# Graph attention, GCN, hypergraph and multi-head attention layers over graph groups

A Trainium2 kernel in raw Bass, and a series of changes to it. Each change is traced through the code, then its result is given.

The kernel processes groups of four graphs through three stages, A, B and C, and in turn `t` works on group `t` of A, `t - 1` of B and `t - 2` of C. `run` gives PE, ScalarE, VectorE, GpSimd and the SP queue the same `SCHEDULE`, and each takes the steps it has; three turns are unrolled, the middle ones form a hardware loop and the last are unrolled again. A setup phase combines weights with matmuls and splits each weight named in `PARTED` into a `high` copy (ScalarE) and a `rest` difference (VectorE). All matmuls go to the eight PSUM banks of `ps`, from which ScalarE and VectorE read them. Only semaphores order the engines, with wait values computed from the group number.

## The inputs

The reference program's inputs, by name, type and shape:

~~~text
x: float32 [64, 128, 256]
adj: float32 [64, 128, 128]
L0_gnn_Wq_w: float32 [256, 256]
L0_gnn_Wq_b: float32 [256]
L0_gnn_Wk_w: float32 [256, 256]
L0_gnn_Wk_b: float32 [256]
L0_gnn_Wv_w: float32 [256, 256]
L0_gnn_Wv_b: float32 [256]
L1_gnn_W1: float32 [256, 256]
L1_gnn_b1: float32 [256]
L1_gnn_W2: float32 [256, 256]
L1_gnn_b2: float32 [256]
L1_gnn_W3: float32 [256, 256]
L1_gnn_b3: float32 [256]
L2_gnn_W1: float32 [512, 256]
L2_gnn_b1: float32 [512]
L2_gnn_gamma: float32 [512]
L2_gnn_beta: float32 [512]
L2_gnn_W2: float32 [256, 512]
L2_gnn_b2: float32 [256]
L3_gnn_Wq: float32 [256, 256]
L3_gnn_bq: float32 [256]
L3_gnn_Wk: float32 [256, 256]
L3_gnn_bk: float32 [256]
L3_gnn_Wv: float32 [256, 256]
L3_gnn_bv: float32 [256]
L3_gnn_Wo: float32 [256, 256]
L3_gnn_bo: float32 [256]
~~~

## The kernel

This version passes the check below. Parts that the changes do not touch are left out, as marked.

~~~python
from contextlib import ExitStack
import concourse.bass as bass
from concourse import mybir
F32 = mybir.dt.float32
F32R = mybir.dt.float32r
ALU = mybir.AluOpType
ACT = mybir.ActivationFunctionType
AX = mybir.AxisListType
P = 128
D = 256
C = D // P
GB = 4
N4 = GB * P
HID = 512
HC = HID // P
HEADS = 8
DH = D // HEADS
JR = P // DH
EPS = 1e-5
ATT = 2.0 * DH ** -0.5
BIASES = [("bq0", C, 1), ("bk0", C, 1), ("b1", C, 1), ("b2", C, 1), ("bup", HC, 1), ("gamma", HC, 1), ("beta", HC, 1),
          ("bqk3", 2 * C, 1), ("bv3", C, 1)]
SETUP = [("Wq0", C, D), ("Wk0", C, D), ("Wv0T", C, D + 2), ("WdownT", HC, D + 2)]
IN_PR = [("W1", C, D), ("W2", C, D)]
IN_QKT = [("WupT", C, HID), ("Wqk3T", C, 2 * D)]
IN_UPT = [("W3", C, D), ("Wv3T", C, D), ("WoT", C, D)]
WEIGHTS = BIASES + SETUP + IN_PR + IN_QKT + IN_UPT
def width(weights):
    return sum(c * n for _, c, n in weights)
ROWS = ["bv0", "b3", "bdown", "bo3"]
SCHEDULE = [
    ("A", "att_t"), ("B", "gcn_3a0"), ("C", "mha_xt"), ("B", "gcn_3a1"), ("C", "x2_bias"), ("B", "x1_stats"),
    ("B", "x1_norm"), ("A", "incidence"), ("C", "mha_qk"), ("A", "att_scores"), ("C", "mha_scores0"), ("A", "att_v"),
    ("C", "mha_max0"), ("A", "att_exp"), ("C", "mha_exp0a"), ("C", "mha_exp0b"), ("C", "mha_max1"), ("C", "mha_scores1"),
    ("C", "mha_v0"), ("C", "mha_v1"), ("A", "att_turn"), ("C", "mha_div0"), ("C", "mha_max2"), ("C", "mha_exp1a"),
    ("B", "hyper_x"), ("C", "mha_exp1b"), ("B", "x1_twice"), ("C", "mha_exp2a"), ("A", "att_out"), ("B", "hyper_rest"),
    ("A", "att_res1"), ("C", "mha_div1"), ("A", "x0_stats"), ("C", "mha_max3"), ("A", "x0_norm"), ("B", "hyper_up"),
    ("B", "up_out0"), ("B", "up_out1"), ("C", "mha_exp2b"), ("A", "gram"), ("A", "degrees"), ("C", "mha_turn0"),
    ("C", "mha_turn1"), ("A", "gram_scale"), ("A", "gcn_ax"), ("C", "mha_div2"), ("C", "mha_ctx0"),
    ("B", "up_high"), ("B", "up_rest0"), ("C", "mha_exp3a"), ("A", "gcn_1"), ("C", "mha_exp3b"), ("C", "mha_div3"),
    ("C", "mha_wo0"), ("C", "mha_turn2"), ("B", "up_rest1"), ("A", "gcn_2s0"), ("A", "gcn_2s1"), ("C", "mha_turn3"),
    ("B", "squares"), ("B", "square_sum"), ("A", "gcn_2a"), ("C", "mha_ctx1"), ("B", "hyper_down0"), ("A", "x0_bias"),
    ("A", "x_split"), ("C", "mha_wo1"), ("C", "x3_stats0"), ("B", "hyper_down1"), ("C", "x3_stats1"), ("A", "x_rest"),
    ("A", "gcn_3s0"), ("B", "hyper_out"), ("B", "x2_stats"), ("C", "x3_norm0"), ("C", "x3_norm1"), ("B", "x2_norm"),
    ("A", "gcn_3s1"), ("A", "gram_turn"),
]
PARTED = ["att", "Wv0T", "W1", "W2", "W3", "WupT", "WdownT", "Wqk3T", "Wv3T", "WoT"]
def build(nc, A):
    NG = A["x"].shape[0]
    ctx = ExitStack()
    with ctx:
        def sb(name, shape, dtype=F32):
            return ctx.enter_context(nc.sbuf_tensor(name, shape, dtype))
        def sem(name):
            return ctx.enter_context(nc.semaphore(name))
        ps = ctx.enter_context(nc.psum_tensor("ps", [P, 8, 512], F32))
# ... lines 57 to 134 left out
        qk_done = sem("qk_done"); qk_ready = sem("qk_ready"); v3_done = sem("v3_done"); v3_ready = sem("v3_ready")
        s3h_done = sem("mha_scores_done"); masked_ready = sem("masked_ready"); mx_step = sem("mx_step")
        mx_ready = sem("mx_ready"); exp_ready = sem("exp_ready"); den_step = sem("den_step"); pr_ready = sem("pr_ready")
        prT_done = sem("prT_done"); prT_act = sem("prT_even_ready"); prT_dve = sem("prT_odd_ready")
        ctx_done = sem("ctx_done"); ctx_ready = sem("ctx_ready"); x2b_ready = sem("x2b_ready")
        wo_done = sem("wo_done"); res3_ready = sem("res3_ready"); x3_ready = sem("x3_ready")
        block = ctx.enter_context(nc.Block())
        def run(eng, steps, last_in_loop=NG - 1):
            def turn(t):
                for stage, name in SCHEDULE:
                    back = "ABC".index(stage)
                    if name in steps and not (isinstance(t, int) and not 0 <= t - back < NG):
                        steps[name](t - back)
            for t in range(3):
                turn(t)
            with eng.Fori(3, last_in_loop + 1) as t:
                turn(t)
            for t in range(last_in_loop + 1, NG + 2):
                turn(t)
        def ahead(n, k, g):
            return n * (min(g + k, NG - 1) + 1) if isinstance(g, int) else n * (g + k + 1)
        def att_bank(b):
            return (b + 2) % 4
        def turn_bank(b):
            return 4 if b in (0, 3) else 6
        def first(g):
            return isinstance(g, int) and g == 0
        def final(g):
            return isinstance(g, int) and g == NG - 1
        @block.sync
        def _(sp):
# ... lines 166 to 173 left out
            sp.dma_start(adjTA[:], A["adjT"][0]).then_inc(adjTA_in, 16)
            sp.dma_start(upT_flat[:, 0:width(IN_UPT)], A["weights"][:, at[n_b + n_s + n_p + n_q]:at[-1]]).then_inc(weights_in, 16)
            sp.dma_start(pr_flat[:, width(SETUP):width(SETUP + IN_PR)], A["weights"][:, at[n_b + n_s]:at[n_b + n_s + n_p]]).then_inc(weights_in, 16)
            sp.dma_start(qkT_flat, A["weights"][:, at[n_b + n_s + n_p]:at[n_b + n_s + n_p + n_q]]).then_inc(weights_in, 16)
            sp.dma_start(adjB[:], A["adj"][0]).then_inc(adjB_in, 16)
            def next_xT(g):
                if not final(g):
                    sp.wait_ge(s0_done, g + 1)
                    sp.dma_start(xT[:], A["xT"][g + 1]).then_inc(xT_in, 16)
            def next_adjA(g):
                if not final(g):
                    sp.wait_ge(p0_ready, GB * g + GB)
                    sp.dma_start(adjA[:], A["adj"][g + 1]).then_inc(adjA_in, 16)
            def next_x(g):
                if not final(g):
                    sp.wait_ge(res0_ready, GB * g + GB)
                    sp.dma_start(x[:], A["x"][g + 1]).then_inc(x_in, 16)
            def next_adjTA(g):
                if not final(g):
                    sp.wait_ge(gcn_done, 2 * g + 2)
                    sp.wait_ge(inc_ready, g + 1)
                    sp.dma_start(adjTA[:], A["adjT"][g + 1]).then_inc(adjTA_in, 16)
            def next_adjB(g):
                if not final(g):
                    sp.wait_ge(masked_ready, GB * g + GB)
                    sp.dma_start(adjB[:], A["adj"][g + 1]).then_inc(adjB_in, 16)
            def store(g):
                sp.wait_ge(x3_ready, GB * g + GB)
                sp.dma_start(A["out"][g], x3[:]).then_inc(out_stored, 16)
            run(sp, {"att_scores": next_xT, "att_turn": next_adjA, "att_out": next_x, "gcn_3a1": next_adjTA,
                     "mha_scores1": next_adjB, "x3_norm1": store}, NG - 2)
            sp.wait_ge(out_stored, 16 * NG)
        @block.tensor
        def _(pe):
            def mm(out, lhsT, rhs, k=0, n=1):
                return pe.matmul(out, lhsT, rhs, start=(k == 0), stop=(k == n - 1))
            def high_passes(out, weight, cols, data, c):
                mm(out, high[weight][:, c, cols], data[:, c, :], 2 * c, 3 * C)
                mm(out, rest[weight][:, c, cols], data[:, c, :], 2 * c + 1, 3 * C)
            def rest_pass(out, weight, cols, data_rest, c):
                return mm(out, high[weight][:, c, cols], data_rest[:, c, :], 2 * C + c, 3 * C)
            def high_rows(out, weight, data, n, chunks=C):
                for c in range(chunks):
                    mm(out, data[:, c, n], high[weight][:, c, :], 2 * c, 3 * chunks)
                    mm(out, data[:, c, n], rest[weight][:, c, :], 2 * c + 1, 3 * chunks)
            def rest_rows(out, weight, data_rest, n, chunks=C):
                for c in range(chunks):
                    last = mm(out, data_rest[:, c, n], high[weight][:, c, :], 2 * chunks + c, 3 * chunks)
                return last
            def graph(b):
                return slice(b * P, (b + 1) * P)
# ... lines 225 to 235 left out
            for f in range(HC):
                mm(ps[:, 3, 0:D], rep[:, C + f, :], w_down[:, f, 0:D], f, HC)
            for f in range(HC):
                last = mm(ps[:, 4, 0:D], rep[:, 2 * C + HC + f, :], w_down[:, f, 0:D], f, HC)
            last.then_inc(setup_mm, 1)
            pe.wait_ge(weights_in, 48)
            for o in range(C):
                last = mm(ps[:, 5, 0:D], rep[:, C + HC + o, :], w_o[:, o, :], o, C)
            last.then_inc(setup_mm, 1)
            pe.wait_ge(ident_ready, 2)
            pe.wait_ge(setup_done, 1)
            def att_t(g):
                if first(g):
                    pe.wait_ge(parts_ready, 2)
                pe.wait_ge(x_high_ready, g + 1)
                for m in range(C):
                    if m == 1 and not first(g):
                        pe.wait_ge(gmT_ready, g)
                    for c in range(C):
                        high_passes(ps[:, 1 - m, :], "att", slice(m * P, (m + 1) * P), xT_high, c)
                pe.wait_ge(x_rest_ready, g + 1)
                for m in range(C):
                    for c in range(C):
                        last = rest_pass(ps[:, 1 - m, :], "att", slice(m * P, (m + 1) * P), xT_rest, c)
                    last.then_inc(t_done, 1)
            def att_v(g):
                for b in range(GB):
                    if b < 2:
# ... lines 264 to 268 left out
                    rest_rows(ps[:, 2 + b % 2, 0:D + 2], "Wv0T", xT_rest, graph(b)).then_inc(v0_done, 1)
            def att_scores(g):
                pe.wait_ge(t_ready, 2 * g + 2)
                for b in range(GB):
                    for c in range(C):
                        last = mm(ps4[:, 0, b], tT[:, c, b * P:(b + 1) * P], xT[:, c, b * P:(b + 1) * P], c, C)
                last.then_inc(s0_done, 1)
            def att_turn(g):
                for b in range(GB):
                    pe.wait_ge(p0_ready, GB * g + b + 1)
                    last = pe.transpose(ps4[:, 1, b], p0[:, b, :], ident[:])
                last.then_inc(p0T_done, 1)
            def att_out(g):
                pe.wait_ge(v0_ready, GB * g + GB)
                pe.wait_ge(p0T_ready, g + 1)
                for b in range(GB):
                    if b < 2 and not (isinstance(g, int) and g < 2):
                        pe.wait_ge(v3_ready, 2 * g - 3 + b)
                    mm(ps[:, att_bank(b), 0:D + 1], p0T[:, b * P:(b + 1) * P], v0[:, b, 0:D + 1]).then_inc(att_done, 1)
            def gcn_ax(g):
                pe.wait_ge(adjTA_in, 16 * g + 16)
                for b in range(GB):
                    pe.wait_ge(x0_ready, GB * g + b + 1)
                    for c in range(C):
                        last = mm(ps4[:, 2 + c, b], x0[:, b, c * P:(c + 1) * P], adjTA[:, b, :])
                last.then_inc(ax_done, 1)
            def gcn_1(g):
                if first(g):
                    pe.wait_ge(parts_ready, 5)
                pe.wait_ge(gm_ready, 2 * g + 2)
                for m in range(C):
                    for c in range(C):
                        pe.wait_ge(ax_ready, 2 * g + c + 1)
                        high_passes(ps[:, m, :], "W1", slice(m * P, (m + 1) * P), axT, c)
                pe.wait_ge(ax_rest, 2 * g + 2)
                for m in range(C):
                    for c in range(C):
                        last = rest_pass(ps[:, m, :], "W1", slice(m * P, (m + 1) * P), fT_rest, c)
                    last.then_inc(z1_done, 1)
            def gcn_2s(g, pair):
# ... lines 309 to 313 left out
                last.then_inc(s2_done, 1)
            def gcn_2a(g):
                for b in range(GB):
                    pe.wait_ge(s2_ready, 2 * g + 1 + b // 2)
# ... lines 318 to 327 left out
            def gcn_3a(g, pair):
                pe.wait_ge(s3_ready, 2 * g + 1 + pair)
                for b in (2 * pair, 2 * pair + 1):
                    last = mm(ps2[:, 2 + pair, b % 2], adjTA[:, b, :], s3[:, b, :])
                last.then_inc(gcn_done, 1)
            def gram(g):
                pe.wait_ge(inc_ready, g + 1)
                pe.wait_ge(res0_ready, GB * g + GB)
                for b in range(GB):
                    last = mm(ps[:, b // 2, (b % 2) * (P + 1):(b % 2 + 1) * (P + 1)], hT[:, b, :], bhT[:, b, :])
                last.then_inc(gram_done, 1)
            def gram_turn(g):
                for b in range(GB):
                    pe.wait_ge(gm_ready, 2 * g + 1 + b // 2)
                    last = pe.transpose(ps4[:, 0, b], gm[:, b, :], ident[:])
                last.then_inc(gmT_done, 1)
            def hyper_x(g):
                if not first(g):
                    pe.wait_ge(masked_ready, GB * g)
# ... lines 347 to 351 left out
            def hyper_up(g):
                def high_part(m):
                    for c in range(C):
                        pe.wait_ge(gx_ready, 2 * g + c + 1)
                        high_passes(ps[:, 4 + m, :], "WupT", slice(m * P, (m + 1) * P), gxT, c)
                def rest_part(m):
                    for c in range(C):
                        last = rest_pass(ps[:, 4 + m, :], "WupT", slice(m * P, (m + 1) * P), fT_rest, c)
                    last.then_inc(up_done, 1)
                if first(g):
                    pe.wait_ge(parts_ready, len(PARTED))
                high_part(0)
                high_part(1)
                pe.wait_ge(gx_rest, 2 * g + 2)
                rest_part(0)
                rest_part(1)
                for m in (2, 3):
                    high_part(m)
                    rest_part(m)
            def hyper_down(g, half):
                pe.wait_ge(up_high_ready, g + 1)
                pe.wait_ge(up_rest_ready, 2 * g + 2)
                for b in (2 * half, 2 * half + 1):
                    if b == 3 and not first(g):
                        pe.wait_ge(res3_ready, 2 * g)
                    high_rows(ps[:, 4 + b, 0:D + 2], "WdownT", up_high, graph(b), HC)
                    rest_rows(ps[:, 4 + b, 0:D + 2], "WdownT", up_rest, graph(b), HC)
                pe.wait_ge(sqs_ready, g + 1)
                for b in (2 * half, 2 * half + 1):
                    mm(ps[:, 4 + b, D + 1:D + 2], sqs[:, 0, b * P:(b + 1) * P], mean_mat[:, 0:1]).then_inc(down_done, 1)
            def hyper_out(g):
                for b in range(GB):
                    pe.wait_ge(y2_ready, GB * g + b + 1)
                    last = mm(ps2[:, 4 + b // 2, b % 2], gmT[:, b, :], y2[:, b, :])
                    if b % 2:
                        last.then_inc(hyper_done, 1)
            def mha_xt(g):
                for b in range(GB):
                    pe.wait_ge(x2_ready, GB * g + b + 1)
                    for c in range(C):
                        last = pe.transpose(ps4[:, 6 + c, b], x2[:, b, c * P:(c + 1) * P], ident[:])
                last.then_inc(x2T_done, 1)
            def mha_qk(g):
                def high_part(m):
                    for c in range(C):
                        pe.wait_ge(x2T_ready, 2 * g + c + 1)
                        high_passes(ps[:, 4 + m, :], "Wqk3T", slice(m * P, (m + 1) * P), x2T, c)
                def rest_part(m):
                    for c in range(C):
                        last = rest_pass(ps[:, 4 + m, :], "Wqk3T", slice(m * P, (m + 1) * P), fT_rest, c)
                    last.then_inc(qk_done, 1)
# ... lines 403 to 410 left out
            def mha_v(g, pair):
                if pair == 0:
                    pe.wait_ge(res1_ready, ahead(2, 1, g))
                    pe.wait_ge(v0_ready, ahead(GB, 2, g))
                for b in (2 * pair, 2 * pair + 1):
                    high_rows(ps2[:, 2 + pair, b % 2], "Wv3T", x2T, graph(b))
                    last = rest_rows(ps2[:, 2 + pair, b % 2], "Wv3T", fT_rest, graph(b))
                last.then_inc(v3_done, 1)
# ... lines 419 to 439 left out
            def mha_ctx(g, pair):
                pe.wait_ge(v3_ready, 2 * g + pair + 1)
                pe.wait_ge(prT_act, GB * g + 2 * pair + 2)
                pe.wait_ge(prT_dve, GB * g + 2 * pair + 2)
                for bb in range(2):
                    b = 2 * pair + bb
                    for i in range(C):
                        for j in range(JR):
                            h = JR * i + j
                            last = mm(ps4[j * DH:(j + 1) * DH, 4 + 2 * pair, 2 * i + bb], v3[:, b, h * DH:(h + 1) * DH],
                                      prT[:, bb, 2 * j + i, :])
                last.then_inc(ctx_done, 1)
# ... lines 452 to 473 left out
        def _(act):
            def att_t(g):
                for m in range(C):
                    act.wait_ge(t_done, 2 * g + m + 1)
                    act.activation(tT[:, m, :], ps[:, 1 - m, :], ACT.Identity, bias=t0[:, m:m + 1]).then_inc(t_ready, 1)
# ... lines 479 to 490 left out
            def att_turn(g):
                act.wait_ge(p0T_done, g + 1)
                act.copy(p0T[:], ps[:, 1, :]).then_inc(p0T_ready, 1)
            def mha_v(g, k):
                act.wait_ge(v3_done, 2 * g + k + 1)
                act.copy(v3[:, 2 * k:2 * k + 2, :], ps2[:, 2 + k]).then_inc(v3_ready, 1)
            def gcn_ax(g):
                act.wait_ge(ax_done, g + 1)
                for c in range(C):
                    act.copy(axT[:, c, :], ps[:, 2 + c, :]).then_inc(ax_ready, 1)
            def gcn_1(g):
                for m in range(C):
                    act.wait_ge(z1_done, 2 * g + m + 1)
                    act.activation(z1T[:, m, :], ps[:, m, :], ACT.Relu, bias=b_g1[:, m, :]).then_inc(z1_full, 1)
            def gcn_2s(g, k):
                act.wait_ge(s2_done, 2 * g + k + 1)
                act.copy(s2[:, 2 * k:2 * k + 2, :], ps2[:, 2 + k]).then_inc(s2_ready, 1)
            def gcn_2a(g):
                act.wait_ge(z2_done, g + 1)
                for m in range(C):
                    act.activation(z2T[:, m, :], ps[:, m, :], ACT.Relu, bias=b_g2[:, m, :]).then_inc(z2_full, 1)
            def gcn_3s(g, k):
                act.wait_ge(s3_done, 2 * g + k + 1)
                act.copy(s3[:, 2 * k:2 * k + 2, :], ps2[:, 2 + k]).then_inc(s3_ready, 1)
            def x_high(g):
                act.wait_ge(xT_in, 16 * g + 16)
                act.copy(xT_high[:], xT[:]).then_inc(x_high_ready, 1)
            def x_split(g):
                if not final(g):
                    x_high(g + 1)
            def gram_turn(g):
                act.wait_ge(gmT_done, g + 1)
                if not first(g):
                    act.wait_ge(hyper_done, 2 * g)
                act.copy(gmT[:], ps4[:, 0]).then_inc(gmT_ready, 1)
            def hyper_x(g):
                act.wait_ge(gx_done, g + 1)
                for c in range(C):
                    act.copy(gxT[:, c, :], ps[:, 6 + c, :]).then_inc(gx_ready, 1)
            def up_out(g, half):
                if not first(g):
                    act.wait_ge(sqs_ready, g)
                for f in (2 * half, 2 * half + 1):
                    act.wait_ge(up_done, 4 * g + f + 1)
                    act.activation(upT[:, f, :], ps[:, 4 + f, :], ACT.Relu, bias=b_up[:, f, :]).then_inc(up_ready, 1)
            def squares(g):
                for f in range(HC):
                    act.wait_ge(up_rest_ready, 2 * g + 1 + f // 2)
                    act.activation(upT[:, f, :], upT[:, f, :], ACT.Square).then_inc(sq_ready, 1)
            def mha_xt(g):
                act.wait_ge(x2T_done, g + 1)
                for c in range(C):
                    act.copy(x2T[:, c, :], ps[:, 6 + c, :]).then_inc(x2T_ready, 1)
            def mha_qk(g):
                for m in range(2 * C):
                    act.wait_ge(qk_done, 4 * g + m + 1)
                    act.activation(qkT[:, m, :], ps[:, 4 + m, :], ACT.Identity, bias=b_qk[:, m, :]).then_inc(qk_ready, 1)
            def mha_exp(g, b, half):
                act.wait_ge(mx_ready, GB * g + b + 1)
                for k in range(half * HEADS // 2, (half + 1) * HEADS // 2):
                    act.activation(pr[:, b, k, :], pr[:, b, k, :], ACT.Exp, bias=mx[:, b, 1, k:k + 1], scale=ATT,
                                   accum_out=den[:, b, 0, k:k + 1]).then_inc(exp_ready, 1)
            def mha_turn(g, b):
                act.wait_ge(prT_done, GB * g + b + 1)
                act.copy(prT[:, b % 2, 0:4, :], ps4[:, turn_bank(b)]).then_inc(prT_act, 1)
            def mha_ctx(g, pair):
                act.wait_ge(ctx_done, 2 * g + pair + 1)
                act.copy(ctxT[:].rearrange("p i b n -> p (i b) n"), ps4[:, 4 + 2 * pair]).then_inc(ctx_ready, 1)
            x_high(0)
            for name in PARTED:
                if name == "att":
                    act.wait_ge(att_ready, 1)
                if name == "W1":
                    act.wait_ge(weights_in, 48)
                if name == "WdownT":
                    act.wait_ge(setup_done, 1)
                act.copy(high[name][:], w[name][:]).then_inc(parts_high, 1)
            run(act, {
                "att_t": att_t, "att_v": att_v, "att_exp": att_exp, "att_turn": att_turn, "gcn_ax": gcn_ax, "gcn_1": gcn_1,
                "mha_v0": lambda g: mha_v(g, 0), "mha_v1": lambda g: mha_v(g, 1),
                "gram_turn": gram_turn, "gcn_2a": gcn_2a, "x_split": x_split,
                "gcn_3s0": lambda g: gcn_3s(g, 0), "gcn_3s1": lambda g: gcn_3s(g, 1),
                "gcn_2s0": lambda g: gcn_2s(g, 0), "gcn_2s1": lambda g: gcn_2s(g, 1), "squares": squares,
                "hyper_x": hyper_x, "up_out0": lambda g: up_out(g, 0), "up_out1": lambda g: up_out(g, 1), "mha_xt": mha_xt, "mha_qk": mha_qk,
                "mha_exp0a": lambda g: mha_exp(g, 0, 0), "mha_exp0b": lambda g: mha_exp(g, 0, 1),
                "mha_exp1a": lambda g: mha_exp(g, 1, 0), "mha_exp1b": lambda g: mha_exp(g, 1, 1),
# ... lines 577 to 582 left out
        def _(dve):
            dve.memset(ones[:], 1.0)
            dve.memset(mean_mat[:], 1.0 / HID)
            dve.memset(v0[:, :, D:D + 1], 1.0).then_inc(ones_ready, 1)
            dve.wait_ge(ones_ready, 1)
            dve.wait_ge(setup_in, 48)
            for c in range(C):
                dve.tensor_scalar(rep[:, c, :], ones[:], bq0[:, c, :], None, ALU.mult)
            for f in range(HC):
                dve.tensor_scalar(rep[:, C + f, :], ones[:], bet[:, f, :], None, ALU.mult)
                dve.tensor_scalar(rep[:, 2 * C + HC + f, :], mean_mat[:], gam[:, f, :], None, ALU.mult)
            for c in range(C):
                last = dve.tensor_scalar(rep[:, C + HC + c, :], ones[:], w["bv3"][:, c, :], None, ALU.mult)
            last.then_inc(consts_ready, 1)
            def make_rest(name):
                dve.wait_ge(parts_high, PARTED.index(name) + 1)
                dve.tensor_tensor(rest[name][:], w[name][:], high[name][:], ALU.subtract).then_inc(parts_ready, 1)
            dve.wait_ge(setup_mm, 1)
            for m in range(C):
                dve.tensor_copy(w["att"][:, m, :], ps[:, m, 0:D])
                dve.tensor_copy(t0[:, m:m + 1], ps[:, m, D:D + 1])
                last = dve.tensor_copy(w["Wv0T"][:, m, D:D + 1], ps[:, m, D + 1:D + 2])
            last.then_inc(att_ready, 1)
            dve.tensor_copy(c0[:], ps[:, 2, 0:1])
            make_rest("att")
# ... lines 608 to 614 left out
            dve.wait_ge(setup_mm, 3)
            dve.tensor_tensor(r_o, r_o, ps[:, 5, 0:D], ALU.add).then_inc(setup_done, 1)
            for name in PARTED[2:]:
                make_rest(name)
            def residue(g, bank, high_part, high_ready, ready):
                for c in range(C):
                    dve.wait_ge(high_ready, C * g + c + 1)
                    dve.tensor_tensor(fT_rest[:, c, :], ps[:, bank + c, :], high_part[:, c, :], ALU.subtract).then_inc(ready, 1)
            def stats(i, g, pairs, t):
# ... lines 624 to 632 left out
                dve.wait_ge(norm_step[i], base + 2 * n)
                dve.tensor_scalar(var[i][:, bs], mv[i][:, bs, 1], EPS, None, ALU.add).then_inc(norm_step[i], len(pairs))
            def scale(i, g, pairs, t, ready):
                dve.wait_ge(rstd_ready[i], 2 * g + pairs[-1] + 1)
                for b in range(2 * pairs[0], 2 * pairs[-1] + 2):
                    dve.tensor_scalar(t[:, b, :], t[:, b, :], mv[i][:, b, 0:1], rstd[i][:, b:b + 1], ALU.subtract,
                                      ALU.mult).then_inc(ready, 1)
            def x0_stats(g):
                dve.wait_ge(res0_ready, GB * g + GB)
                stats(0, g, (0, 1), x0)
            def x0_norm(g):
                scale(0, g, (0, 1), x0, x0_ready)
            def x1_stats(g):
                dve.wait_ge(res1_ready, 2 * g + 2)
                stats(1, g, (0, 1), x1)
            def x1_norm(g):
                scale(1, g, (0, 1), x1, x1_ready)
            def x2_stats(g):
                dve.wait_ge(res2_ready, 2 * g + 2)
                stats(2, g, (0, 1), x2)
            def x2_norm(g):
                scale(2, g, (0, 1), x2, x2_ready)
            def x3_stats(g, pair):
                dve.wait_ge(res3_ready, 2 * g + pair + 1)
                stats(3, g, (pair,), x3)
            def x3_norm(g, pair):
                scale(3, g, (pair,), x3, x3_ready)
# ... lines 660 to 664 left out
            def att_out(g, pair):
                dve.wait_ge(xb_ready, g + 1)
                for b in (2 * pair, 2 * pair + 1):
                    dve.wait_ge(att_done, GB * g + b + 1)
                    dve.reciprocal(rs0[:, b:b + 1], ps[:, att_bank(b), D:D + 1]).then_inc(rs0_ready, 1)
                    dve.wait_ge(rs0_ready, GB * g + b + 1)
                    dve.scalar_tensor_tensor(out=x0[:, b, :], in0=ps[:, att_bank(b), 0:D], scalar=rs0[:, b:b + 1], in1=x[:, b, :],
                                             op0=ALU.mult, op1=ALU.add).then_inc(res0_ready, 1)
            def gcn_3a(g, k):
                dve.wait_ge(gcn_done, 2 * g + k + 1)
                dve.wait_ge(x0b_ready, g + 1)
                dve.tensor_tensor(x1[:, 2 * k:2 * k + 2, :], ps2[:, 2 + k], x0[:, 2 * k:2 * k + 2, :], ALU.add).then_inc(res1_ready, 1)
            def mha_xt(g):
                residue(g, 6, x2T, x2T_ready, x2T_rest)
            def hyper_rest(g):
                residue(g, 6, gxT, gx_ready, gx_rest)
# ... lines 681 to 685 left out
            def z_rest(g, z, ready, rest_ready):
                dve.wait_ge(ready, C * g + C)
                dve.tensor_tensor(fT_rest[:], z[:], z_high[:], ALU.subtract).then_inc(rest_ready, 1)
            def gcn_1(g):
                z_parts(g, z1T, z1_done, z1_full, z1_ready)
                z_rest(g, z1T, z1_ready, z1_rest)
            def gcn_2a(g):
                z_parts(g, z2T, z2_done, z2_full, z2_ready)
                z_rest(g, z2T, z2_ready, z2_rest)
# ... lines 695 to 699 left out
            def mha_ctx(g, pair):
                dve.wait_ge(ctx_ready, 2 * g + pair + 1)
                dve.tensor_tensor(ctx_rest[:].rearrange("p i b n -> p (i b) n"), ps4[:, 4 + 2 * pair], ctxT[:].rearrange("p i b n -> p (i b) n"),
                                  ALU.subtract).then_inc(ctx_rest_ready, 1)
            def gcn_ax(g):
                residue(g, 2, axT, ax_ready, ax_rest)
            def incidence(g):
                def step(k):
                    dve.wait_ge(inc_step, 4 * g + k)
                dve.wait_ge(adjTA_in, 16 * g + 16)
                dve.tensor_scalar(hT[:], adjTA[:], 0.0, None, ALU.not_equal).then_inc(inc_step, 1)
                dve.tensor_copy(bhT[:, :, P:P + 1], adjTA[:, :, 0:1])
                step(1)
                dve.tensor_reduce(cnt[:, 0, :], hT[:], AX.X, ALU.add).then_inc(inc_step, 1)
                step(2)
                dve.tensor_scalar(cnt[:, 1, :], cnt[:, 0, :], 1.0, None, ALU.max).then_inc(inc_step, 1)
                step(3)
                dve.reciprocal(cnt[:, 2, :], cnt[:, 1, :]).then_inc(inc_step, 1)
                step(4)
                dve.tensor_tensor(bhT[:, :, 0:P], hT[:], cnt[:, 2, :].unsqueeze(2).broadcast_to([P, GB, P]), ALU.mult).then_inc(inc_ready, 1)
            def degrees(g):
                def deg(k):
                    dve.wait_ge(degree_step, 6 * g + k)
# ... lines 723 to 726 left out
                deg(2)
                dve.tensor_scalar(d[1], d[0], 0.0, None, ALU.is_gt).then_inc(degree_step, 1)
                deg(3)
                dve.tensor_scalar(d[2], d[1], 0.0, None, ALU.is_equal).then_inc(degree_step, 1)
                deg(4)
                dve.scalar_tensor_tensor(out=d[3], in0=d[0], scalar=0.0, in1=d[2], op0=ALU.max, op1=ALU.add).then_inc(degree_step, 1)
                deg(5)
                dve.reciprocal(d[4], d[3]).then_inc(degree_step, 1)
            def gram_scale(g):
                dve.wait_ge(degree_step, 6 * g + 6)
                for k in range(2):
# ... lines 738 to 741 left out
            def hyper_down(g, half):
                def step(k):
                    dve.wait_ge(var_step, 8 * g + 4 * half + k)
                bs = slice(2 * half, 2 * half + 2)
                dve.wait_ge(down_done, GB * g + 2 * half + 2)
                for b in (2 * half, 2 * half + 1):
                    last = dve.tensor_copy(mom[:, b, :], ps[:, 4 + b, D:D + 2])
                last.then_inc(var_step, 1)
                step(1)
                dve.tensor_tensor(hv[:, 0, bs], mom[:, bs, 0], mom[:, bs, 0], ALU.mult).then_inc(var_step, 1)
                step(2)
                dve.tensor_tensor(hv[:, 1, bs], mom[:, bs, 1], hv[:, 0, bs], ALU.subtract).then_inc(var_step, 1)
                step(3)
                dve.tensor_scalar(hv[:, 2, bs], hv[:, 1, bs], 0.0, EPS, ALU.max, ALU.add).then_inc(var_step, 1)
                dve.wait_ge(h_rstd_ready, 2 * g + half + 1)
                for b in (2 * half, 2 * half + 1):
                    dve.scalar_tensor_tensor(out=y2[:, b, :], in0=ps[:, 4 + b, 0:D], scalar=hv[:, 3, b:b + 1],
                                             in1=r_down[:], op0=ALU.mult, op1=ALU.add).then_inc(y2_ready, 1)
            def hyper_out(g):
                for k in range(2):
                    dve.wait_ge(hyper_done, 2 * g + k + 1)
                    dve.wait_ge(x1d_ready, g + 1)
                    dve.tensor_tensor(x2[:, 2 * k:2 * k + 2, :], ps2[:, 4 + k], x1[:, 2 * k:2 * k + 2, :], ALU.add).then_inc(res2_ready, 1)
            def mha_scores(g, pair):
                if pair == 0:
                    dve.wait_ge(adjB_in, 16 * g + 16)
                dve.wait_ge(s3h_done, 2 * g + pair + 1)
                for bb in range(2):
                    b = 2 * pair + bb
                    mask = adjB[:, b, :].unsqueeze(1).unsqueeze(1).broadcast_to([P, JR, C, P])
                    dve.tensor_tensor(pr[:, b].rearrange("p (j i) n -> p j i n", i=C), ps4[:, 4:8, 2 * bb:2 * bb + 2, :], mask,
                                      ALU.mult).then_inc(masked_ready, 1)
            def mha_max(g, b):
                dve.wait_ge(masked_ready, GB * g + b + 1)
                dve.tensor_reduce(mx[:, b, 0, :], pr[:, b], AX.X, ALU.max).then_inc(mx_step, 1)
                dve.wait_ge(mx_step, GB * g + b + 1)
                dve.tensor_scalar(mx[:, b, 1, :], mx[:, b, 0, :], -ATT, None, ALU.mult).then_inc(mx_ready, 1)
            def mha_div(g, b):
                dve.wait_ge(exp_ready, HEADS * (GB * g + b + 1))
                dve.reciprocal(den[:, b, 1, :], den[:, b, 0, :]).then_inc(den_step, 1)
            def mha_turn(g, b):
                dve.wait_ge(prT_done, GB * g + b + 1)
                dve.tensor_copy(prT[:, b % 2, 4:8, :], ps4[:, turn_bank(b) + 1]).then_inc(prT_dve, 1)
            def mha_wo(g, pair):
                dve.wait_ge(wo_done, 2 * g + pair + 1)
                if pair == 0 and not first(g):
                    dve.wait_ge(out_stored, 16 * g)
                dve.wait_ge(x2b_ready, g + 1)
                bs = slice(2 * pair, 2 * pair + 2)
                dve.tensor_tensor(x3[:, bs, :], ps2[:, 5 + 2 * pair], x2[:, bs, :], ALU.add).then_inc(res3_ready, 1)
            run(dve, {
                "att_exp": att_exp, "incidence": incidence, "degrees": degrees, "gram_scale": gram_scale,
                "att_out": lambda g: att_out(g, 0), "att_res1": lambda g: att_out(g, 1), "x3_stats0": lambda g: x3_stats(g, 0), "x3_stats1": lambda g: x3_stats(g, 1),
                "gcn_3a0": lambda g: gcn_3a(g, 0), "gcn_3a1": lambda g: gcn_3a(g, 1),
                "mha_xt": mha_xt, "hyper_rest": hyper_rest, "gcn_ax": gcn_ax, "gcn_1": gcn_1, "gcn_2a": gcn_2a, "up_high": up_high_part,
                "mha_ctx0": lambda g: mha_ctx(g, 0), "mha_ctx1": lambda g: mha_ctx(g, 1), "hyper_down0": lambda g: hyper_down(g, 0), "hyper_down1": lambda g: hyper_down(g, 1),
                "hyper_out": hyper_out,
                "x0_stats": x0_stats, "x1_stats": x1_stats, "x2_stats": x2_stats,
                "x0_norm": x0_norm, "x1_norm": x1_norm, "x2_norm": x2_norm,
                "x3_norm0": lambda g: x3_norm(g, 0), "x3_norm1": lambda g: x3_norm(g, 1),
                "mha_scores0": lambda g: mha_scores(g, 0), "mha_scores1": lambda g: mha_scores(g, 1),
                "mha_max0": lambda g: mha_max(g, 0), "mha_max1": lambda g: mha_max(g, 1),
                "mha_max2": lambda g: mha_max(g, 2), "mha_max3": lambda g: mha_max(g, 3),
                "mha_div0": lambda g: mha_div(g, 0), "mha_div1": lambda g: mha_div(g, 1),
                "mha_div2": lambda g: mha_div(g, 2), "mha_div3": lambda g: mha_div(g, 3),
# ... lines 807 to 810 left out
        def _(pool):
# ... lines 812 to 817 left out
            def inv_sqrt(i, g, pairs):
                pool.wait_ge(norm_step[i], 5 * (2 * g + pairs[-1]) + 5)
                bs = slice(2 * pairs[0], 2 * pairs[-1] + 2)
                pool.tensor_tensor(rstd[i][:, bs], var[i][:, bs], neg_half[:, bs], ALU.pow).then_inc(rstd_ready[i], len(pairs))
            def att_t(g):
                pool.wait_ge(x_in, 16 * g + 16)
                pool.tensor_tensor(x[:], x[:], r_v0[:].unsqueeze(1).broadcast_to([P, GB, D]), ALU.add).then_inc(xb_ready, 1)
            def x0_stats(g):
                inv_sqrt(0, g, (0, 1))
            def x1_stats(g):
                inv_sqrt(1, g, (0, 1))
            def x2_stats(g):
                inv_sqrt(2, g, (0, 1))
            def x0_bias(g):
                pool.wait_ge(ax_done, g + 1)
                pool.tensor_tensor(x0[:], x0[:], r_g3[:].unsqueeze(1).broadcast_to([P, GB, D]), ALU.add).then_inc(x0b_ready, 1)
            def x1_twice(g):
                pool.wait_ge(gx_done, g + 1)
                pool.tensor_tensor(x1[:], x1[:], x1[:], ALU.add).then_inc(x1d_step, 1)
                pool.wait_ge(x1d_step, g + 1)
                pool.tensor_tensor(x1[:], x1[:], r_b2[:].unsqueeze(1).broadcast_to([P, GB, D]), ALU.add).then_inc(x1d_ready, 1)
            def up_rest_part(g, half):
                pool.wait_ge(up_high_ready, g + 1)
                fs = slice(2 * half, 2 * half + 2)
                pool.tensor_tensor(up_rest[:, fs, :], upT[:, fs, :], up_high[:, fs, :], ALU.subtract).then_inc(up_rest_ready, 1)
            def squares(g):
                pool.wait_ge(sq_ready, 4 * g + 2)
                pool.tensor_tensor(sqs[:, 1, :], upT[:, 0, :], upT[:, 1, :], ALU.add).then_inc(sqs_step, 1)
                pool.wait_ge(sqs_step, 2 * g + 1)
                pool.wait_ge(sq_ready, 4 * g + 3)
                pool.tensor_tensor(sqs[:, 0, :], sqs[:, 1, :], upT[:, 2, :], ALU.add).then_inc(sqs_step, 1)
                pool.wait_ge(sqs_step, 2 * g + 2)
                pool.wait_ge(sq_ready, 4 * g + 4)
                pool.tensor_tensor(sqs[:, 0, :], sqs[:, 0, :], upT[:, 3, :], ALU.add).then_inc(sqs_ready, 1)
            def hyper_down(g, half):
                pool.wait_ge(var_step, 8 * g + 4 * half + 4)
                bs = slice(2 * half, 2 * half + 2)
                pool.tensor_tensor(hv[:, 3, bs], hv[:, 2, bs], neg_half[:, bs], ALU.pow).then_inc(h_rstd_ready, 1)
            def x3_stats(g, pair):
                inv_sqrt(3, g, (pair,))
            def x2_bias(g):
                pool.wait_ge(x2T_done, g + 1)
                pool.tensor_tensor(x2[:], x2[:], r_o[:].unsqueeze(1).broadcast_to([P, GB, D]), ALU.add).then_inc(x2b_ready, 1)
            def mha_div(g, b):
                pool.wait_ge(den_step, GB * g + b + 1)
                pool.tensor_tensor(pr[:, b], pr[:, b], den[:, b, 1, :].unsqueeze(2).broadcast_to([P, HEADS, P]),
                                   ALU.mult).then_inc(pr_ready, 1)
            def x_rest(g):
                pool.wait_ge(x_high_ready, g + 1)
                pool.tensor_tensor(xT_rest[:], xT[:], xT_high[:], ALU.subtract).then_inc(x_rest_ready, 1)
            def next_x_rest(g):
                if not final(g):
                    x_rest(g + 1)
            x_rest(0)
            pool.wait_ge(setup_done, 1)
            run(pool, {
                "x_rest": next_x_rest,
                "att_t": att_t, "x0_bias": x0_bias, "x2_bias": x2_bias, "x1_twice": x1_twice, "square_sum": squares, "up_rest0": lambda g: up_rest_part(g, 0), "up_rest1": lambda g: up_rest_part(g, 1),
                "x0_stats": x0_stats, "x1_stats": x1_stats, "x2_stats": x2_stats,
                "x3_stats0": lambda g: x3_stats(g, 0), "x3_stats1": lambda g: x3_stats(g, 1),
                "hyper_down0": lambda g: hyper_down(g, 0), "hyper_down1": lambda g: hyper_down(g, 1),
                "mha_div0": lambda g: mha_div(g, 0), "mha_div1": lambda g: mha_div(g, 1),
                "mha_div2": lambda g: mha_div(g, 2), "mha_div3": lambda g: mha_div(g, 3)}, NG - 2)
def kernel(**inputs):
    import numpy as np
    import concourse.bacc as bacc
    from concourse.bass_utils import run_bass_kernel_spmd
# ... lines 885 to 887 left out
    def grouped(a):
        return np.ascontiguousarray(a.reshape(n, GB, *a.shape[1:]).transpose(0, 2, 1, 3))
    def filled(a, k):
        return np.concatenate([a, np.zeros((a.shape[0], k), a.dtype)], axis=1)
# ... lines 892 to 908 left out
    A = {k: nc.dram_tensor(f"in_{k}", a.shape, F32, kind="ExternalInput").ap() for k, a in arrays.items()}
    A["out"] = nc.dram_tensor("out_x", (n, P, GB, D), F32, kind="ExternalOutput").ap()
# ... lines 911 to 915 left out
~~~

## The check

Each version is built for the chip and then run in the instruction-level simulator with its race detector on. The run must end, and the outputs must be finite and agree with the reference within bounds. A version can fail by a data race (a PSUM bank conflict among them), a semaphore race, a deadlock, NaN or inf, wrong values, a read of memory that it has not written, or a refusal by the build. The simulator fills memory that was never written with NaN and refuses most reads of bytes that still belong to an earlier tile.

## Change 1, to the kernel above

~~~diff
--- before.py
+++ after.py
@@ -40,9 +40,31 @@
     ("B", "up_high"), ("B", "up_rest0"), ("C", "mha_exp3a"), ("A", "gcn_1"), ("C", "mha_exp3b"), ("C", "mha_div3"),
     ("C", "mha_wo0"), ("C", "mha_turn2"), ("B", "up_rest1"), ("A", "gcn_2s0"), ("A", "gcn_2s1"), ("C", "mha_turn3"),
     ("B", "squares"), ("B", "square_sum"), ("A", "gcn_2a"), ("C", "mha_ctx1"), ("B", "hyper_down0"), ("A", "x0_bias"),
-    ("A", "x_split"), ("C", "mha_wo1"), ("C", "x3_stats0"), ("B", "hyper_down1"), ("C", "x3_stats1"), ("A", "x_rest"),
-    ("A", "gcn_3s0"), ("B", "hyper_out"), ("B", "x2_stats"), ("C", "x3_norm0"), ("C", "x3_norm1"), ("B", "x2_norm"),
+    ("A", "x_split"), ("C", "mha_wo1"), ("B", "hyper_y0"), ("C", "x3_stats0"), ("B", "hyper_down1"), ("B", "hyper_y1"), ("C", "x3_stats1"), ("A", "x_rest"),
+    ("A", "gcn_3s0"), ("B", "hyper_out"), ("B", "x2_stats"), ("C", "x3_norm0"), ("B", "x2_norm"), ("C", "x3_norm1"),
     ("A", "gcn_3s1"), ("A", "gram_turn"),
+]
+FILL = [
+    ("A", "att_t"), ("B", "gcn_3a0"), ("B", "gcn_3a1"), ("A", "att_v"), ("A", "att_scores"), ("A", "att_exp"),
+    ("B", "x1_stats"), ("A", "att_turn"), ("B", "x1_norm"), ("A", "att_out"), ("A", "att_res1"), ("A", "x0_stats"),
+    ("A", "incidence"), ("A", "x0_norm"), ("A", "gram"), ("A", "degrees"), ("A", "gram_scale"), ("B", "hyper_x"),
+    ("B", "hyper_rest"), ("B", "hyper_up"), ("B", "up_out0"), ("B", "up_out1"), ("A", "gcn_ax"), ("A", "gcn_1"),
+    ("B", "x1_twice"), ("B", "up_high"), ("B", "up_rest0"), ("B", "up_rest1"), ("A", "gcn_2s0"), ("A", "gcn_2s1"),
+    ("B", "squares"), ("B", "square_sum"), ("A", "x0_bias"), ("B", "hyper_down0"), ("A", "gcn_2a"), ("B", "hyper_y0"),
+    ("B", "hyper_down1"), ("B", "hyper_y1"), ("A", "x_split"), ("A", "x_rest"), ("A", "gcn_3s0"), ("B", "hyper_out"),
+    ("B", "x2_stats"), ("B", "x2_norm"), ("A", "gcn_3s1"), ("A", "gram_turn"),
+]
+DRAIN = [
+    ("B", "gcn_3a0"), ("C", "mha_xt"), ("B", "gcn_3a1"), ("C", "mha_qk"), ("B", "x1_stats"), ("C", "x2_bias"),
+    ("B", "x1_norm"), ("C", "mha_scores0"), ("C", "mha_v0"), ("C", "mha_v1"), ("C", "mha_max0"), ("C", "mha_exp0a"),
+    ("C", "mha_exp0b"), ("C", "mha_max1"), ("C", "mha_scores1"), ("C", "mha_exp1a"), ("C", "mha_div0"), ("C", "mha_max2"),
+    ("B", "hyper_x"), ("C", "mha_exp1b"), ("B", "hyper_rest"), ("C", "mha_max3"), ("C", "mha_div1"), ("C", "mha_exp2a"),
+    ("B", "hyper_up"), ("B", "up_out0"), ("B", "up_out1"), ("B", "up_high"), ("B", "x1_twice"), ("C", "mha_exp2b"),
+    ("C", "mha_turn0"), ("C", "mha_turn1"), ("C", "mha_div2"), ("B", "up_rest0"), ("C", "mha_exp3a"), ("C", "mha_ctx0"),
+    ("C", "mha_exp3b"), ("C", "mha_wo0"), ("C", "mha_turn2"), ("C", "mha_div3"), ("B", "up_rest1"), ("C", "mha_turn3"),
+    ("B", "squares"), ("B", "square_sum"), ("C", "x3_stats0"), ("C", "mha_ctx1"), ("C", "x3_norm0"), ("B", "hyper_down0"),
+    ("C", "mha_wo1"), ("B", "hyper_y0"), ("B", "hyper_down1"), ("B", "hyper_y1"), ("B", "hyper_out"), ("B", "x2_stats"),
+    ("C", "x3_stats1"), ("B", "x2_norm"), ("C", "x3_norm1"),
 ]
 PARTED = ["att", "Wv0T", "W1", "W2", "W3", "WupT", "WdownT", "Wqk3T", "Wv3T", "WoT"]
 def build(nc, A):
@@ -141,7 +163,10 @@
         block = ctx.enter_context(nc.Block())
         def run(eng, steps, last_in_loop=NG - 1):
             def turn(t):
-                for stage, name in SCHEDULE:
+                order = SCHEDULE
+                if isinstance(t, int):
+                    order = FILL if t < 2 else DRAIN if t >= NG else SCHEDULE
+                for stage, name in order:
                     back = "ABC".index(stage)
                     if name in steps and not (isinstance(t, int) and not 0 <= t - back < NG):
                         steps[name](t - back)
@@ -840,15 +865,6 @@
                 pool.wait_ge(up_high_ready, g + 1)
                 fs = slice(2 * half, 2 * half + 2)
                 pool.tensor_tensor(up_rest[:, fs, :], upT[:, fs, :], up_high[:, fs, :], ALU.subtract).then_inc(up_rest_ready, 1)
-            def squares(g):
-                pool.wait_ge(sq_ready, 4 * g + 2)
-                pool.tensor_tensor(sqs[:, 1, :], upT[:, 0, :], upT[:, 1, :], ALU.add).then_inc(sqs_step, 1)
-                pool.wait_ge(sqs_step, 2 * g + 1)
-                pool.wait_ge(sq_ready, 4 * g + 3)
-                pool.tensor_tensor(sqs[:, 0, :], sqs[:, 1, :], upT[:, 2, :], ALU.add).then_inc(sqs_step, 1)
-                pool.wait_ge(sqs_step, 2 * g + 2)
-                pool.wait_ge(sq_ready, 4 * g + 4)
-                pool.tensor_tensor(sqs[:, 0, :], sqs[:, 0, :], upT[:, 3, :], ALU.add).then_inc(sqs_ready, 1)
             def hyper_down(g, half):
                 pool.wait_ge(var_step, 8 * g + 4 * half + 4)
                 bs = slice(2 * half, 2 * half + 2)
@@ -872,7 +888,7 @@
             pool.wait_ge(setup_done, 1)
             run(pool, {
                 "x_rest": next_x_rest,
-                "att_t": att_t, "x0_bias": x0_bias, "x2_bias": x2_bias, "x1_twice": x1_twice, "square_sum": squares, "up_rest0": lambda g: up_rest_part(g, 0), "up_rest1": lambda g: up_rest_part(g, 1),
+                "att_t": att_t, "x0_bias": x0_bias, "x2_bias": x2_bias, "x1_twice": x1_twice, "up_rest0": lambda g: up_rest_part(g, 0), "up_rest1": lambda g: up_rest_part(g, 1),
                 "x0_stats": x0_stats, "x1_stats": x1_stats, "x2_stats": x2_stats,
                 "x3_stats0": lambda g: x3_stats(g, 0), "x3_stats1": lambda g: x3_stats(g, 1),
                 "hyper_down0": lambda g: hyper_down(g, 0), "hyper_down1": lambda g: hyper_down(g, 1),
~~~

The change adds `FILL` and `DRAIN` orders for the first and last turns, names `hyper_y0` and `hyper_y1` in the schedules, and removes `squares` with its `square_sum` entry from GpSimd. Two things are to be checked: whether `FILL` and `DRAIN` keep the engines' waits free of a cycle, and whether some engine still writes `sqs` and increments `sqs_ready` for each group.

`run` gives every engine one common list per turn: `FILL` for turns 0 and 1, `DRAIN` from turn `NG`. In turn 1, group 0 of stage B goes through `hyper_x`, `hyper_rest`, `hyper_up`, `up_out0`, `up_high`, `up_rest0`, `squares`, `square_sum`, `hyper_down0`, and each printed wait of these steps, except the one on `sqs_ready`, names a producer ahead of it. `hyper_y0` and `hyper_y1` receive no function; the `y2` code is still inside VectorE's `hyper_down`. The order brings no cycle up to there.

The deleted GpSimd `squares` summed into `sqs` and incremented `sqs_ready` once per group, as PE's wait for `g + 1` needs. The diff gives `square_sum` to no other engine, so the count stays 0.

In `hyper_down(0, 0)` PE issues the passes for `b` 0 and 1 and stops at `pe.wait_ge(sqs_ready, g + 1)`, needing 1. The matmuls that increment `down_done` stand behind that wait, so VectorE's `hyper_down(0, 0)` waits for 2 with 0. ScalarE goes on to `gcn_2a(1)` and waits for `z2_done` 2, while PE's `gcn_2a(1)` is queued behind `hyper_down0`. No engine can move.

Verdict: it deadlocks.

Result: the version deadlocked.

~~~text
DeadlockException: Deadlock detected!
simulate(): machine quiescent with 55 timeline(s) still parked — deadlock:
  core 0 I-2446: parked on SemWait { wait: SyncWait { sync_type: semaphore, id: 157, ant_name: Some("z2_done"), wait_mode: sem_ge_imm, wait_value: Some(2), wait_reg: None }, receive_overhead_ns: 8 }
  core 0 I-2447: parked on DeviceAcquire { device: Engine { engine: Activation, component: WAIT_STAGE }, role: OTHER, parts: DeviceParts { mask: 65535, mode: 0 } }
  core 0 I-2449: parked on DeviceAcquire { device: Engine { engine: Activation, component: WAIT_STAGE }, role: OTHER, parts: DeviceParts { mask: 65535, mode: 0 } }
  core 0 I-2451: parked on DeviceAcquire { device: Engine { engine: Activation, component: WAIT_STAGE }, role: OTHER, parts: DeviceParts { mask: 65535, mode: 0 } }
[cut]
~~~

## Change 2, to the kernel above

This one passes the check and is taken as given; a later change starts from it.

~~~diff
--- before.py
+++ after.py
@@ -40,8 +40,8 @@
     ("B", "up_high"), ("B", "up_rest0"), ("C", "mha_exp3a"), ("A", "gcn_1"), ("C", "mha_exp3b"), ("C", "mha_div3"),
     ("C", "mha_wo0"), ("C", "mha_turn2"), ("B", "up_rest1"), ("A", "gcn_2s0"), ("A", "gcn_2s1"), ("C", "mha_turn3"),
     ("B", "squares"), ("B", "square_sum"), ("A", "gcn_2a"), ("C", "mha_ctx1"), ("B", "hyper_down0"), ("A", "x0_bias"),
-    ("A", "x_split"), ("C", "mha_wo1"), ("C", "x3_stats0"), ("B", "hyper_down1"), ("C", "x3_stats1"), ("A", "x_rest"),
-    ("A", "gcn_3s0"), ("B", "hyper_out"), ("B", "x2_stats"), ("C", "x3_norm0"), ("C", "x3_norm1"), ("B", "x2_norm"),
+    ("A", "x_split"), ("C", "mha_wo1"), ("B", "hyper_y0"), ("C", "x3_stats0"), ("B", "hyper_down1"), ("B", "hyper_y1"), ("C", "x3_stats1"), ("A", "x_rest"),
+    ("A", "gcn_3s0"), ("B", "hyper_out"), ("B", "x2_stats"), ("C", "x3_norm0"), ("B", "x2_norm"), ("C", "x3_norm1"),
     ("A", "gcn_3s1"), ("A", "gram_turn"),
 ]
 PARTED = ["att", "Wv0T", "W1", "W2", "W3", "WupT", "WdownT", "Wqk3T", "Wv3T", "WoT"]
@@ -293,8 +293,6 @@
                         last = mm(ps4[:, 2 + c, b], x0[:, b, c * P:(c + 1) * P], adjTA[:, b, :])
                 last.then_inc(ax_done, 1)
             def gcn_1(g):
-                if first(g):
-                    pe.wait_ge(parts_ready, 5)
                 pe.wait_ge(gm_ready, 2 * g + 2)
                 for m in range(C):
                     for c in range(C):
@@ -358,8 +356,6 @@
                     for c in range(C):
                         last = rest_pass(ps[:, 4 + m, :], "WupT", slice(m * P, (m + 1) * P), fT_rest, c)
                     last.then_inc(up_done, 1)
-                if first(g):
-                    pe.wait_ge(parts_ready, len(PARTED))
                 high_part(0)
                 high_part(1)
                 pe.wait_ge(gx_rest, 2 * g + 2)
@@ -753,6 +749,16 @@
                 dve.tensor_tensor(hv[:, 1, bs], mom[:, bs, 1], hv[:, 0, bs], ALU.subtract).then_inc(var_step, 1)
                 step(3)
                 dve.tensor_scalar(hv[:, 2, bs], hv[:, 1, bs], 0.0, EPS, ALU.max, ALU.add).then_inc(var_step, 1)
+            def squares(g):
+                dve.wait_ge(sq_ready, 4 * g + 2)
+                dve.tensor_tensor(sqs[:, 1, :], upT[:, 0, :], upT[:, 1, :], ALU.add).then_inc(sqs_step, 1)
+                dve.wait_ge(sqs_step, 2 * g + 1)
+                dve.wait_ge(sq_ready, 4 * g + 3)
+                dve.tensor_tensor(sqs[:, 0, :], sqs[:, 1, :], upT[:, 2, :], ALU.add).then_inc(sqs_step, 1)
+                dve.wait_ge(sqs_step, 2 * g + 2)
+                dve.wait_ge(sq_ready, 4 * g + 4)
+                dve.tensor_tensor(sqs[:, 0, :], sqs[:, 0, :], upT[:, 3, :], ALU.add).then_inc(sqs_ready, 1)
+            def hyper_y(g, half):
                 dve.wait_ge(h_rstd_ready, 2 * g + half + 1)
                 for b in (2 * half, 2 * half + 1):
                     dve.scalar_tensor_tensor(out=y2[:, b, :], in0=ps[:, 4 + b, 0:D], scalar=hv[:, 3, b:b + 1],
@@ -794,7 +800,7 @@
                 "att_out": lambda g: att_out(g, 0), "att_res1": lambda g: att_out(g, 1), "x3_stats0": lambda g: x3_stats(g, 0), "x3_stats1": lambda g: x3_stats(g, 1),
                 "gcn_3a0": lambda g: gcn_3a(g, 0), "gcn_3a1": lambda g: gcn_3a(g, 1),
                 "mha_xt": mha_xt, "hyper_rest": hyper_rest, "gcn_ax": gcn_ax, "gcn_1": gcn_1, "gcn_2a": gcn_2a, "up_high": up_high_part,
-                "mha_ctx0": lambda g: mha_ctx(g, 0), "mha_ctx1": lambda g: mha_ctx(g, 1), "hyper_down0": lambda g: hyper_down(g, 0), "hyper_down1": lambda g: hyper_down(g, 1),
+                "mha_ctx0": lambda g: mha_ctx(g, 0), "mha_ctx1": lambda g: mha_ctx(g, 1), "square_sum": squares, "hyper_y0": lambda g: hyper_y(g, 0), "hyper_y1": lambda g: hyper_y(g, 1), "hyper_down0": lambda g: hyper_down(g, 0), "hyper_down1": lambda g: hyper_down(g, 1),
                 "hyper_out": hyper_out,
                 "x0_stats": x0_stats, "x1_stats": x1_stats, "x2_stats": x2_stats,
                 "x0_norm": x0_norm, "x1_norm": x1_norm, "x2_norm": x2_norm,
@@ -840,15 +846,6 @@
                 pool.wait_ge(up_high_ready, g + 1)
                 fs = slice(2 * half, 2 * half + 2)
                 pool.tensor_tensor(up_rest[:, fs, :], upT[:, fs, :], up_high[:, fs, :], ALU.subtract).then_inc(up_rest_ready, 1)
-            def squares(g):
-                pool.wait_ge(sq_ready, 4 * g + 2)
-                pool.tensor_tensor(sqs[:, 1, :], upT[:, 0, :], upT[:, 1, :], ALU.add).then_inc(sqs_step, 1)
-                pool.wait_ge(sqs_step, 2 * g + 1)
-                pool.wait_ge(sq_ready, 4 * g + 3)
-                pool.tensor_tensor(sqs[:, 0, :], sqs[:, 1, :], upT[:, 2, :], ALU.add).then_inc(sqs_step, 1)
-                pool.wait_ge(sqs_step, 2 * g + 2)
-                pool.wait_ge(sq_ready, 4 * g + 4)
-                pool.tensor_tensor(sqs[:, 0, :], sqs[:, 0, :], upT[:, 3, :], ALU.add).then_inc(sqs_ready, 1)
             def hyper_down(g, half):
                 pool.wait_ge(var_step, 8 * g + 4 * half + 4)
                 bs = slice(2 * half, 2 * half + 2)
@@ -872,7 +869,7 @@
             pool.wait_ge(setup_done, 1)
             run(pool, {
                 "x_rest": next_x_rest,
-                "att_t": att_t, "x0_bias": x0_bias, "x2_bias": x2_bias, "x1_twice": x1_twice, "square_sum": squares, "up_rest0": lambda g: up_rest_part(g, 0), "up_rest1": lambda g: up_rest_part(g, 1),
+                "att_t": att_t, "x0_bias": x0_bias, "x2_bias": x2_bias, "x1_twice": x1_twice, "up_rest0": lambda g: up_rest_part(g, 0), "up_rest1": lambda g: up_rest_part(g, 1),
                 "x0_stats": x0_stats, "x1_stats": x1_stats, "x2_stats": x2_stats,
                 "x3_stats0": lambda g: x3_stats(g, 0), "x3_stats1": lambda g: x3_stats(g, 1),
                 "hyper_down0": lambda g: hyper_down(g, 0), "hyper_down1": lambda g: hyper_down(g, 1),
~~~

## Change 3, on top of change 2

~~~diff
--- before.py
+++ after.py
@@ -293,6 +293,8 @@
                         last = mm(ps4[:, 2 + c, b], x0[:, b, c * P:(c + 1) * P], adjTA[:, b, :])
                 last.then_inc(ax_done, 1)
             def gcn_1(g):
+                if first(g):
+                    pe.wait_ge(parts_ready, 5)
                 pe.wait_ge(gm_ready, 2 * g + 2)
                 for m in range(C):
                     for c in range(C):
@@ -356,6 +358,8 @@
                     for c in range(C):
                         last = rest_pass(ps[:, 4 + m, :], "WupT", slice(m * P, (m + 1) * P), fT_rest, c)
                     last.then_inc(up_done, 1)
+                if first(g):
+                    pe.wait_ge(parts_ready, len(PARTED))
                 high_part(0)
                 high_part(1)
                 pe.wait_ge(gx_rest, 2 * g + 2)
~~~

The change puts back the first-group waits on `parts_ready` in `gcn_1` and `hyper_up` on PE. Two things are to be checked: whether a `parts_ready` count of 5 means that the `W1` parts read by `gcn_1` are complete, and whether `parts_ready` can reach `len(PARTED)` without depending on work that PE issues after the wait in `hyper_up`.

`parts_ready` rises by 1 in each `make_rest`. The loop `for name in PARTED[2:]` begins with `W1`, so at most the two names it skips, `att` and `Wv0T`, are counted ahead of it. A count of 5 therefore includes at least the loop's first three, `W1`, `W2` and `W3`. `make_rest("W1")` itself waits for `parts_high` 3, which ScalarE reaches only once the third copy, `high["W1"]`, is done. Both operands that `high_passes` takes for `"W1"` are complete.

`len(PARTED)` is 10, and `make_rest` waits for nothing but `parts_high`. ScalarE raises that once per name in a loop ahead of `run(act, ...)`. The loop waits for `att_ready`, for `weights_in` 48 (three SP transfers of 16) and for `setup_done`; VectorE increments the first and last after `setup_mm` 1 and 3. PE's setup matmuls raise `setup_mm` before `pe.wait_ge(setup_done, 1)`, ahead of every turn.

`hyper_up(0)` runs in turn 1, and `first(g)` holds only for the integer 0, so the loop turns carry no such wait. All ten counts come from setup work, and PE passes both waits.

Verdict: it passes the check.

Result: the version passed the check.

## Change 4, on top of change 3

~~~diff
--- before.py
+++ after.py
@@ -557,14 +557,11 @@
                 act.wait_ge(ctx_done, 2 * g + pair + 1)
                 act.copy(ctxT[:].rearrange("p i b n -> p (i b) n"), ps4[:, 4 + 2 * pair]).then_inc(ctx_ready, 1)
             x_high(0)
-            for name in PARTED:
-                if name == "att":
-                    act.wait_ge(att_ready, 1)
-                if name == "W1":
-                    act.wait_ge(weights_in, 48)
-                if name == "WdownT":
-                    act.wait_ge(setup_done, 1)
-                act.copy(high[name][:], w[name][:]).then_inc(parts_high, 1)
+            act.wait_ge(weights_in, 48)
+            act.wait_ge(setup_done, 1)
+            for name in ["att"] + PARTED:
+                last = act.copy(high[name][:], w[name][:])
+            last.then_inc(parts_high, 1)
             run(act, {
                 "att_t": att_t, "att_v": att_v, "att_exp": att_exp, "att_turn": att_turn, "gcn_ax": gcn_ax, "gcn_1": gcn_1,
                 "mha_v0": lambda g: mha_v(g, 0), "mha_v1": lambda g: mha_v(g, 1),
~~~

The change makes ScalarE wait for `weights_in` and `setup_done` before copying any weight into `high`, copies `att` twice, and increments `parts_high` only on the last copy. Two things are to be checked: whether `parts_high` reaches the count that each `make_rest` waits for, and whether `setup_done` can be incremented without any of the copies that now follow the wait on it.

`make_rest` waits for `parts_high` at `PARTED.index(name) + 1`: 1 for `att`, 3 for `W1`, 10 for `WoT`. The new loop makes eleven copies, two of them of `att`, but `last.then_inc(parts_high, 1)` stands after the loop and adds 1 in all. The wait for 3 could never be met. This fault is not reached, because an earlier wait already stops the engines at a count of 0.

`setup_done` has its increment on VectorE, on `dve.tensor_tensor(r_o, r_o, ps[:, 5, 0:D], ALU.add)`. In that queue, which is strict FIFO, `make_rest("att")` stands ahead of it.

The circle closes in three steps. ScalarE finishes `x_high(0)`, gets `weights_in` 48 from the three SP transfers, and parks on `act.wait_ge(setup_done, 1)` with 0. VectorE writes `w["att"]`, increments `att_ready`, and parks in `make_rest("att")` on `parts_high` 1 with 0. That 1 comes from ScalarE's last copy, behind its wait, while `setup_done` comes from behind VectorE's. PE and GpSimd also wait for `setup_done`, so no compute engine begins a turn.

Verdict: it deadlocks.

Result: the version deadlocked.

~~~text
DeadlockException: Deadlock detected!
simulate(): machine quiescent with 29 timeline(s) still parked — deadlock:
  core 0 I-194: parked on SemWait { wait: SyncWait { sync_type: semaphore, id: 103, ant_name: Some("setup_done"), wait_mode: sem_ge_imm, wait_value: Some(1), wait_reg: None }, receive_overhead_ns: 12 }
  core 0 I-2330: parked on SemWait { wait: SyncWait { sync_type: semaphore, id: 103, ant_name: Some("setup_done"), wait_mode: sem_ge_imm, wait_value: Some(1), wait_reg: None }, receive_overhead_ns: 8 }
  core 0 I-2331: parked on DeviceAcquire { device: Engine { engine: Activation, component: WAIT_STAGE }, role: OTHER, parts: DeviceParts { mask: 65535, mode: 0 } }
  core 0 I-2332: parked on DeviceAcquire { device: Engine { engine: Activation, component: WAIT_STAGE }, role: OTHER, parts: DeviceParts { mask: 65535, mode: 0 } }
[cut]
~~~
